# A change to a kernel

A Trainium2 kernel in Tile for eight cores. Each change is traced through the code before it is run; then its result is given, and at the end why.

## The inputs

From the reference program:

~~~python
kernel_name = 'mk_xattn_ffn_d1_seqx_r8_828e6c'
~~~

The reference program's inputs, by name, type and shape, before any split over the cores:

~~~text
x: bfloat16 [64, 128, 128]
ctx_768: bfloat16 [64, 77, 96]
L0_xattn_q_w: bfloat16 [128, 128]
L0_xattn_q_b: bfloat16 [128]
L0_xattn_kv_w: bfloat16 [96, 256]
L0_xattn_kv_b: bfloat16 [256]
L0_xattn_proj_w: bfloat16 [128, 128]
L0_xattn_proj_b: bfloat16 [128]
L0_ffn_gamma: bfloat16 [128]
L0_ffn_beta: bfloat16 [128]
L0_ffn_router_w: bfloat16 [8, 128]
L0_ffn_W1: bfloat16 [8, 128, 512]
L0_ffn_W2: bfloat16 [8, 512, 128]
~~~

## The kernel

This version passes the check below.

~~~python
import numpy as np
from concourse import mybir, bass
import concourse.tile as tile
SH = ("core_a", "core_b", "hbm")
def input_shard_spec():
    return {"x": (SH, None, None), "ctx_768": (SH, None, None)}
def kernel(tc, ins, outs):
    nc = tc.nc
    bf = mybir.dt.bfloat16
    f32 = mybir.dt.float32
    AF = mybir.ActivationFunctionType
    OP = mybir.AluOpType
    AX = mybir.AxisListType
    x, ctx = ins["x"], ins["ctx_768"]
    out = outs[0]
    B, N, D, M, C, H, E, F = 8, 128, 128, 77, 96, 16, 8, 512
    scale = 8.0 ** -0.5
    p = np.arange(128)
    mk = np.zeros((128, 4 + 4 * M), np.float32)
    for j in range(4):
        mk[:, j] = ((p // 8) % 4 == j)
        mk[:, 4 + j * M:4 + (j + 1) * M] = ((p % 32) == j)[:, None]
    mk_d = nc.inline_tensor(mk)
    from contextlib import ExitStack
    with ExitStack() as st:
        cp = st.enter_context(tc.sbuf_pool(name="cp", bufs=1))
        wk = st.enter_context(tc.sbuf_pool(name="wk", bufs=2))
        ps = st.enter_context(tc.psum_pool(name="ps", bufs=1))
        def pA(name):
            return ps.tile([128, 2, 512], f32, name=name, tag="A", bufs=3)
        def pS(name, tag, dt=f32):
            return ps.tile([128, 512 if dt == f32 else 1024], dt, name=name, tag=tag, bufs=1)
        xs = cp.tile([128, B, D], bf, name="xs")
        cs = cp.tile([M, B, C], bf, name="cs")
        qw = cp.tile([D, D], bf, name="qw")
        kvw = cp.tile([C + 1, 2 * D], bf, name="kvw")
        cols = cp.tile([128, 3], bf, name="cols")
        mkt = cp.tile([128, 4 + 4 * M], bf, name="mkt")
        pb = cp.tile([128, D], bf, name="pb")
        pw = cp.tile([D, D], bf, name="pw")
        rw = cp.tile([E, D], bf, name="rw")
        w1 = cp.tile([D, E, F], bf, name="w1")
        w2 = cp.tile([128, E, 4, D], bf, name="w2")
        xr = x[:, :, :].rearrange("b n d -> n b d")
        cr = ctx[:, :, :].rearrange("b m c -> m b c")
        w1r = ins["L0_ffn_W1"][:, :, :].rearrange("e d f -> d e f")
        w2r = ins["L0_ffn_W2"][:, :, :].rearrange("e (c f) d -> f e c d", f=128)
        nc.sync.dma_start(out=xs[:, 0:2], in_=xr[:, 0:2])
        nc.scalar.dma_start(out=cs[:, 0:4], in_=cr[:, 0:4])
        nc.sync.dma_start(out=kvw[0:C], in_=ins["L0_xattn_kv_w"][:, :])
        nc.scalar.dma_start(out=kvw[C:C + 1], in_=ins["L0_xattn_kv_b"][:].unsqueeze(0))
        nc.sync.dma_start(out=qw[:], in_=ins["L0_xattn_q_w"][:, :])
        nc.scalar.dma_start(out=cols[:, 0:1], in_=ins["L0_xattn_q_b"][:].unsqueeze(1))
        nc.gpsimd.dma_start(out=mkt[:], in_=mk_d[:, :])
        nc.sync.dma_start(out=xs[:, 2:8], in_=xr[:, 2:8])
        nc.sync.dma_start(out=cs[:, 4:8], in_=cr[:, 4:8])
        nc.sync.dma_start(out=cols[:, 1:2], in_=ins["L0_ffn_gamma"][:].unsqueeze(1))
        nc.sync.dma_start(out=cols[:, 2:3], in_=ins["L0_ffn_beta"][:].unsqueeze(1))
        nc.sync.dma_start(out=pb[:], in_=ins["L0_xattn_proj_b"][:].unsqueeze(0).to_broadcast([128, D]))
        nc.sync.dma_start(out=pw[:], in_=ins["L0_xattn_proj_w"][:, :])
        nc.sync.dma_start(out=rw[:], in_=ins["L0_ffn_router_w"][:, :])
        for e0 in range(0, E, 4):
            nc.sync.dma_start(out=w1[:, e0:e0 + 4], in_=w1r[:, e0:e0 + 4])
            for e in range(e0, e0 + 4):
                nc.sync.dma_start(out=w2[:, e], in_=w2r[:, e])
        idf = cp.tile([128, 128], f32, name="idf")
        nc.gpsimd.memset(idf[:], 0.0)
        nc.gpsimd.affine_select(out=idf[:], in_=idf[:], compare_op=OP.not_equal, fill=1.0, base=0,
                                pattern=[[-1, 128]], channel_multiplier=1)
        idb = cp.tile([128, 128], bf, name="idb")
        nc.gpsimd.tensor_copy(idb[:], idf[:])
        nh = cp.tile([128, 4], f32, name="nh")
        nc.gpsimd.memset(nh[:], -0.5)
        dummy = cp.tile([128, 1], f32, name="dummy")
        nc.scalar.activation(dummy[:], nh[:, 0:1], AF.Exp)
        ctxT = cp.tile([C + 1, B * M], bf, name="ctxT")
        nc.gpsimd.memset(ctxT[C:C + 1, :], 1.0)
        qbs = cp.tile([128, 1], f32, name="qbs")
        nc.gpsimd.tensor_scalar(qbs[:], cols[:, 0:1], scale, None, op0=OP.mult)
        mkf = cp.tile([128, 4], f32, name="mkf")
        nc.gpsimd.tensor_copy(mkf[:], mkt[:, 0:4])
        v9 = cp.tile([M, B, H, 9], bf, name="v9")
        nc.gpsimd.memset(v9[:, :, :, 8:9], 1.0)
        mx = cp.tile([128, 2, 4, 32], bf, name="mx")
        nc.gpsimd.memset(mx[:], 0.0)
        ebase = cp.tile([128, 4 * E], f32, name="ebase")
        nc.gpsimd.memset(ebase[:], float(np.exp(1.0 / 1.5)))
        st1 = cp.tile([128, B, 6], f32, name="st1")
        mv1 = cp.tile([128, B, 2], f32, name="mv1")
        r1 = cp.tile([128, B], f32, name="r1")
        xn = cp.tile([128, B, D], bf, name="xn")
        xnT = cp.tile([D, B * N], bf, name="xnT")
        qT = cp.tile([128, B * N], bf, name="qT")
        kT = cp.tile([128, B, M], bf, name="kT")
        kb = cp.tile([128, B, 4, M], bf, name="kb")
        def stage_ln(g):
            pr = slice(2 * g, 2 * g + 2)
            for b in (2 * g, 2 * g + 1):
                nc.vector.bn_stats(st1[:, b], xs[:, b])
                nc.vector.bn_aggr(mv1[:, b], st1[:, b])
            nc.vector.tensor_scalar(r1[:, pr], mv1[:, pr, 1], 1e-5, None, op0=OP.add)
            nc.gpsimd.tensor_tensor(r1[:, pr], r1[:, pr], nh[:, 0:2], op=OP.pow)
            for b in (2 * g, 2 * g + 1):
                nc.vector.tensor_scalar(xn[:, b], xs[:, b], mv1[:, b, 0:1], r1[:, b:b + 1], op0=OP.subtract, op1=OP.mult)
        def stage_q(g, tag):
            tp = pS("tp", tag, bf)
            for i in range(2):
                nc.tensor.transpose(tp[:, i * 128:(i + 1) * 128], xn[:, 2 * g + i], idb[:])
            cols_ = slice(g * 256, (g + 1) * 256)
            nc.scalar.copy(xnT[:, cols_], tp[:, 0:256])
            qp = pS("qp", tag)
            nc.tensor.matmul(qp[:, 0:256], lhsT=qw[:], rhs=xnT[:, cols_], start=True, stop=True)
            nc.scalar.activation(qT[:, cols_], qp[:, 0:256], AF.Identity, bias=qbs[:, 0:1], scale=scale)
        def stage_kv(g, tags, eng):
            ctp = pS("ctp", tags[0], bf)
            for b in range(4):
                nc.tensor.transpose(ctp[0:C, b * 78:b * 78 + M], cs[:, 4 * g + b], idb[0:M, 0:M])
            nc.vector.tensor_copy(ctxT[0:C, g * 4 * M:(g + 1) * 4 * M].rearrange("c (b m) -> c b m", m=M),
                                  ctp[0:C, 0:312].rearrange("c (b m) -> c b m", m=78)[:, :, 0:M])
            kp = pS("kp", tags[1])
            nc.tensor.matmul(kp[:, 0:4 * M], lhsT=kvw[:, 0:D], rhs=ctxT[:, g * 4 * M:(g + 1) * 4 * M], start=True, stop=True)
            nc.vector.tensor_copy(kT[:, 4 * g:4 * g + 4], kp[:, 0:4 * M].rearrange("p (b m) -> p b m", m=M))
            for j in range(4):
                eng.tensor_scalar(kb[:, 4 * g:4 * g + 4, j], kT[:, 4 * g:4 * g + 4], mkf[:, j:j + 1], None, op0=OP.mult)
            vp = pS("vp", tags[0])
            for b in range(4):
                nc.tensor.matmul(vp[0:M, b * 128:(b + 1) * 128], lhsT=ctxT[:, (4 * g + b) * M:(4 * g + b + 1) * M],
                                 rhs=kvw[:, D:2 * D], start=True, stop=True)
            nc.scalar.copy(v9[:, 4 * g:4 * g + 4, :, 0:8], vp[0:M, :].rearrange("m (b h d) -> m b h d", h=H, d=8))
        xb = cp.tile([128, B, D], f32, name="xb")
        x1 = cp.tile([128, B, D], f32, name="x1")
        st2 = cp.tile([128, B, 6], f32, name="st2")
        mv2 = cp.tile([128, B, 2], f32, name="mv2")
        ra = cp.tile([128, B, 4], f32, name="ra")
        zs = cp.tile([128, B, D], f32, name="zs")
        res = cp.tile([128, B, D], f32, name="res")
        nbf = cp.tile([D, B * N], bf, name="nbf")
        lg = cp.tile([128, B, E], f32, name="lg")
        S_of, nm_of, P_of, O_of, on_of, ot_of, nf_of = {}, {}, {}, {}, {}, {}, {}
        def s_mm(b, u):
            S = pA("S")
            S_of[b, u] = S
            for gg in range(2):
                g = 2 * u + gg
                nc.tensor.matmul(S[:, gg, 0:4 * M], lhsT=qT[32 * g:32 * g + 32, b * 128:(b + 1) * 128],
                                 rhs=kb[32 * g:32 * g + 32, b].rearrange("p j m -> p (j m)"), start=True, stop=True)
            nc.vector.tensor_reduce(mx[:, b % 2, 2 * u:2 * u + 2, 0:4], S[:, :, 0:4 * M].rearrange("p g (j m) -> p g j m", m=M),
                                    op=OP.max, axis=AX.X, negate=True)
        def nm_t(b):
            S = S_of[b, 1]
            nc.tensor.matmul(S[:, 1, 320:448], lhsT=mx[:, b % 2].rearrange("p g j -> p (g j)"), rhs=idb[:], start=True, stop=True)
            nm = wk.tile([128, 128], bf, name="nm")
            nc.scalar.copy(nm[:], S[:, 1, 320:448])
            nm_of[b] = nm
        def t_mm(b, u):
            T = pA("T")
            bs = slice(b * 128, (b + 1) * 128)
            nm = nm_of[b]
            for j in range(4):
                for gg in range(2):
                    g = 2 * u + gg
                    nc.tensor.matmul(T[0:M, gg, j * 128:(j + 1) * 128], lhsT=kb[32 * g:32 * g + 32, b, j],
                                     rhs=qT[32 * g:32 * g + 32, bs], start=True, stop=False)
                for gg in range(2):
                    g = 2 * u + gg
                    nc.tensor.matmul(T[0:M, gg, j * 128:(j + 1) * 128], lhsT=mkt[32 * g:32 * g + 32, 4 + j * M:4 + (j + 1) * M],
                                     rhs=nm[32 * g:32 * g + 32, :], start=False, stop=True)
            P = wk.tile([M, 2, 512], bf, name="P", bufs=3)
            nc.scalar.activation(P[:], T[0:M], AF.Exp)
            P_of[b, u] = P
        def pv(b, u):
            if u == 0:
                O_of[b] = pS("O", "O")
            O, P = O_of[b], P_of[b, u]
            for gg in range(2):
                for j in range(4):
                    h = (2 * u + gg) * 4 + j
                    nc.tensor.matmul(O[:, h * 9:(h + 1) * 9], lhsT=P[:, gg, j * 128:(j + 1) * 128], rhs=v9[:, b, h],
                                     start=True, stop=True)
        def norm(b):
            Ov = O_of[b][:, 0:144].rearrange("p (h d) -> p h d", d=9)
            rec = wk.tile([128, H, 1], f32, name="rec")
            nc.vector.reciprocal(rec[:], Ov[:, :, 8:9])
            on = wk.tile([128, H, 8], bf, name="on")
            nc.vector.tensor_tensor(on[:], Ov[:, :, 0:8], rec[:].to_broadcast([128, H, 8]), op=OP.mult)
            on_of[b] = on
        def o_t(b):
            otp = pS("otp", "M", bf)
            nc.tensor.transpose(otp[:, 0:128], on_of[b][:].rearrange("p h d -> p (h d)"), idb[:])
            ot = wk.tile([128, 128], bf, name="ot")
            nc.scalar.copy(ot[:], otp[:, 0:128])
            ot_of[b] = ot
        def proj(b):
            pp = pS("pp", "M")
            nc.tensor.matmul(pp[:, 0:128], lhsT=ot_of[b][:], rhs=pw[:], start=True, stop=True)
            nc.vector.tensor_tensor(x1[:, b], pp[:, 0:128], xb[:, b], op=OP.add)
            nc.vector.bn_stats(st2[:, b], x1[:, b])
            nc.vector.bn_aggr(mv2[:, b], st2[:, b])
            nc.gpsimd.tensor_scalar(ra[:, b, 0:1], mv2[:, b, 1:2], 1e-5, None, op0=OP.add)
            nc.gpsimd.tensor_scalar(ra[:, b, 1:2], mv2[:, b, 1:2], 1.0 + 1e-5, 1e-10, op0=OP.mult, op1=OP.add)
            nc.gpsimd.tensor_tensor(ra[:, b, 2:4], ra[:, b, 0:2], nh[:, 0:2], op=OP.pow)
        def zscale(b):
            nc.vector.tensor_scalar(zs[:, b], x1[:, b], mv2[:, b, 0:1], ra[:, b, 3:4], op0=OP.subtract, op1=OP.mult)
            z = wk.tile([128, D], f32, name="z")
            nc.gpsimd.tensor_scalar(z[:], x1[:, b], mv2[:, b, 0:1], ra[:, b, 2:3], op0=OP.subtract, op1=OP.mult)
            nc.gpsimd.tensor_tensor(res[:, b], z[:], x1[:, b], op=OP.add)
        def z_t(b):
            ztp = pS("ztp", "M")
            nc.tensor.transpose(ztp[:, 0:128], zs[:, b], idf[:])
            nc.scalar.activation(nbf[:, b * 128:(b + 1) * 128], ztp[:, 0:128], AF.Identity, scale=gam, bias=bet)
            nf = wk.tile([128, 128], f32, name="nf")
            nc.vector.tensor_scalar(nf[:], ztp[:, 0:128], gam, bet, op0=OP.mult, op1=OP.add)
            nf_of[b] = nf
        m8 = cp.tile([128, B, 8], f32, name="m8")
        def logit(b):
            lp = pS("lp", "M")
            nc.tensor.matmul(lp[:, 0:E], lhsT=nf_of[b][:], rhs=rwT[:], start=True, stop=True)
            nc.vector.tensor_copy(lg[:, b], lp[:, 0:E])
            nc.vector.max(m8[:, b], lg[:, b])
        le = cp.tile([128, B, E], f32, name="le")
        sm = cp.tile([128, B, 1], f32, name="sm")
        sel = cp.tile([128, B, E], f32, name="sel")
        wd = cp.tile([128, B, E], f32, name="wd")
        def router(g):
            q = slice(4 * g, 4 * g + 4)
            nc.gpsimd.tensor_tensor(le[:, q], lg[:, q], m8[:, q, 0:1].to_broadcast([128, 4, E]), op=OP.subtract)
            nc.gpsimd.tensor_tensor(le[:, q], ebase[:].rearrange("p (b e) -> p b e", e=E), le[:, q], op=OP.pow)
            nc.vector.tensor_tensor(sel[:, q], lg[:, q], m8[:, q, 1:2].to_broadcast([128, 4, E]), op=OP.is_ge)
            nc.vector.tensor_reduce(sm[:, q], le[:, q], op=OP.add, axis=AX.X)
            nc.vector.reciprocal(sm[:, q], sm[:, q])
            nc.vector.tensor_tensor(sel[:, q], sel[:, q], sm[:, q].to_broadcast([128, 4, E]), op=OP.mult)
            nc.vector.tensor_tensor(wd[:, q], le[:, q], sel[:, q], op=OP.mult)
        every = cp.tile([128, 2, 8, 512], bf, name="every")
        yb = cp.tile([128, 2, 512], bf, name="yb")
        hs_of = {}
        def mm1(g, e):
            hs = wk.tile([128, 4, 512], bf, name="hs", bufs=3)
            for c2 in range(2):
                hp = pA("hp")
                for c in range(2):
                    nc.tensor.matmul(hp[:, c], lhsT=w1[:, e, (2 * c2 + c) * 128:(2 * c2 + c + 1) * 128],
                                     rhs=nbf[:, g * 512:(g + 1) * 512], start=True, stop=True)
                nc.scalar.activation(hs[:, 2 * c2:2 * c2 + 2], hp[:], AF.Silu)
            hs_of[g, e] = hs
        def mm2(g, e):
            hs = hs_of[g, e]
            yp = pS("yp", "MO"[e % 2])
            for t in range(4):
                for c in range(4):
                    nc.tensor.matmul(yp[:, t * 128:(t + 1) * 128], lhsT=hs[:, c, t * 128:(t + 1) * 128], rhs=w2[:, e, c],
                                     start=(c == 0), stop=(c == 3))
            for t in range(4):
                b = 4 * g + t
                o = res[:, b] if e < E - 1 else yb[:, g, t * 128:(t + 1) * 128]
                nc.vector.scalar_tensor_tensor(o, yp[:, t * 128:(t + 1) * 128], wd[:, b, e:e + 1], res[:, b], op0=OP.mult, op1=OP.add)
        def finish(g):
            with tc.collective(replica_groups=[list(range(8))], shared_outs=[every[:, g]], sems=1) as cc:
                inc = cc.remote_dma_broadcast_einops(every[:, g], yb[:, g], remote_sem=cc.sems[0], repeat="R p f -> S p R f")
                cc.wait_inc(cc.sems[0], inc, acquire=[every[:, g]])
            ov = out[:, :, :].rearrange("(r b) n d -> b n r d", r=8)
            for t in range(4):
                eng = nc.sync if t % 2 == 0 else nc.scalar
                eng.dma_start(out=ov[4 * g + t], in_=every[:, g, :, t * 128:(t + 1) * 128])
        stage_ln(0)
        stage_kv(0, "OM", nc.vector)
        stage_q(0, "O")
        s_mm(0, 0)
        s_mm(0, 1)
        stage_ln(1)
        nm_t(0)
        s_mm(1, 0)
        colf = cp.tile([128, 3], f32, name="colf")
        nc.gpsimd.tensor_copy(colf[:], cols[:])
        gam, bet = colf[:, 1:2], colf[:, 2:3]
        nc.gpsimd.tensor_tensor(xb[:], xs[:], pb[:].unsqueeze(1).to_broadcast([128, B, D]), op=OP.add)
        rwf = cp.tile([E, D], f32, name="rwf")
        rwT = cp.tile([D, E], f32, name="rwT")
        for b in range(B + 1):
            if b < B:
                t_mm(b, 0)
            if b + 1 < B:
                s_mm(b + 1, 1)
            if b > 0:
                pv(b - 1, 1)
                norm(b - 1)
            if b > 1:
                zscale(b - 2)
            if b == 0:
                stage_q(1, "M")
            if b == 1:
                stage_q(2, "M")
            if b == 3:
                stage_q(3, "M")
            if b < B:
                t_mm(b, 1)
            if b + 1 < B:
                nm_t(b + 1)
            if b > 1:
                z_t(b - 2)
            if b + 2 < B:
                s_mm(b + 2, 0)
            if b > 0:
                o_t(b - 1)
            if b < B:
                pv(b, 0)
            if b > 1:
                logit(b - 2)
            if b > 0:
                proj(b - 1)
            if b == 0:
                stage_ln(2)
                nc.gpsimd.tensor_copy(rwf[:], rw[:])
                rp = pS("rp", "M")
                nc.tensor.transpose(rp[:, 0:E], rwf[:], idf[0:E, 0:E])
                nc.vector.tensor_copy(rwT[:], rp[:, 0:E])
            if b == 1:
                stage_kv(1, "MM", nc.gpsimd)
                stage_ln(3)
            if b == 5:
                router(0)
        zscale(B - 1)
        mm1(0, 0)
        z_t(B - 1)
        mm1(0, 1)
        logit(B - 1)
        router(1)
        seq = [(g, e) for g in range(2) for e in range(E)]
        for k in range(2, len(seq) + 2):
            if k < len(seq):
                mm1(*seq[k])
            mm2(*seq[k - 2])
            if seq[k - 2][1] == E - 1:
                finish(seq[k - 2][0])
~~~

## The check

Each version is built for the chip and then run in the instruction-level simulator with its race detector on. The run must end, and the outputs must be finite and agree with the reference within bounds. A version can fail by a data race, a semaphore race, a deadlock, NaN or inf, wrong values, a read of memory that it has not written, or a refusal by the build. The simulator fills memory that was never written with NaN and refuses most reads of bytes that still belong to an earlier tile. Tile gives a tile its slot at its first write; tiles of one tag take their slots in the order in which the code first writes them, while other ready work may be reordered; a deadlock over slots is found when the kernel is built.

## Change 1, to the kernel above

~~~diff
--- before.py
+++ after.py
@@ -1,4 +1,5 @@
 import numpy as np
+import ml_dtypes
 from concourse import mybir, bass
 import concourse.tile as tile
 SH = ("core_a", "core_b", "hbm")
@@ -16,16 +17,22 @@
     B, N, D, M, C, H, E, F = 8, 128, 128, 77, 96, 16, 8, 512
     scale = 8.0 ** -0.5
     p = np.arange(128)
-    mk = np.zeros((128, 4 + 4 * M), np.float32)
+    mk = np.zeros((128, 4 * M + 128), np.float32)
+    mf = np.zeros((128, 4 + 128), np.float32)
     for j in range(4):
-        mk[:, j] = ((p // 8) % 4 == j)
-        mk[:, 4 + j * M:4 + (j + 1) * M] = ((p % 32) == j)[:, None]
-    mk_d = nc.inline_tensor(mk)
+        mk[:, j * M:(j + 1) * M] = ((p % 32) == j)[:, None]
+        mf[:, j] = ((p // 8) % 4 == j)
+    mk[:, 4 * M:] = np.eye(128)
+    mf[:, 4:] = np.eye(128)
+    mk_d = nc.inline_tensor(mk.astype(ml_dtypes.bfloat16))
+    mf_d = nc.inline_tensor(mf)
     from contextlib import ExitStack
     with ExitStack() as st:
         cp = st.enter_context(tc.sbuf_pool(name="cp", bufs=1))
         wk = st.enter_context(tc.sbuf_pool(name="wk", bufs=2))
         ps = st.enter_context(tc.psum_pool(name="ps", bufs=1))
+        ET = mybir.EngineType
+        st.enter_context(tc.manual_schedule(engines={ET.PE, ET.Activation, ET.DVE, ET.Pool, ET.SP}))
         def pA(name):
             return ps.tile([128, 2, 512], f32, name=name, tag="A", bufs=3)
         def pS(name, tag, dt=f32):
@@ -35,7 +42,8 @@
         qw = cp.tile([D, D], bf, name="qw")
         kvw = cp.tile([C + 1, 2 * D], bf, name="kvw")
         cols = cp.tile([128, 3], bf, name="cols")
-        mkt = cp.tile([128, 4 + 4 * M], bf, name="mkt")
+        mkt = cp.tile([128, 4 * M + 128], bf, name="mkt")
+        mft = cp.tile([128, 4 + 128], f32, name="mft")
         pb = cp.tile([128, D], bf, name="pb")
         pw = cp.tile([D, D], bf, name="pw")
         rw = cp.tile([E, D], bf, name="rw")
@@ -47,44 +55,39 @@
         w2r = ins["L0_ffn_W2"][:, :, :].rearrange("e (c f) d -> f e c d", f=128)
         nc.sync.dma_start(out=xs[:, 0:2], in_=xr[:, 0:2])
         nc.scalar.dma_start(out=cs[:, 0:4], in_=cr[:, 0:4])
-        nc.sync.dma_start(out=kvw[0:C], in_=ins["L0_xattn_kv_w"][:, :])
+        nc.sync.dma_start(out=mkt[:], in_=mk_d[:, :])
+        nc.scalar.dma_start(out=kvw[0:C], in_=ins["L0_xattn_kv_w"][:, :])
+        nc.sync.dma_start(out=qw[:], in_=ins["L0_xattn_q_w"][:, :])
         nc.scalar.dma_start(out=kvw[C:C + 1], in_=ins["L0_xattn_kv_b"][:].unsqueeze(0))
-        nc.sync.dma_start(out=qw[:], in_=ins["L0_xattn_q_w"][:, :])
-        nc.scalar.dma_start(out=cols[:, 0:1], in_=ins["L0_xattn_q_b"][:].unsqueeze(1))
-        nc.gpsimd.dma_start(out=mkt[:], in_=mk_d[:, :])
         nc.sync.dma_start(out=xs[:, 2:8], in_=xr[:, 2:8])
+        nc.scalar.dma_start(out=mft[:], in_=mf_d[:, :])
+        nc.sync.dma_start(out=cols[:, 0:1], in_=ins["L0_xattn_q_b"][:].unsqueeze(1))
         nc.sync.dma_start(out=cs[:, 4:8], in_=cr[:, 4:8])
+        nc.sync.dma_start(out=pw[:], in_=ins["L0_xattn_proj_w"][:, :])
+        nc.sync.dma_start(out=pb[:], in_=ins["L0_xattn_proj_b"][:].unsqueeze(0).to_broadcast([128, D]))
         nc.sync.dma_start(out=cols[:, 1:2], in_=ins["L0_ffn_gamma"][:].unsqueeze(1))
         nc.sync.dma_start(out=cols[:, 2:3], in_=ins["L0_ffn_beta"][:].unsqueeze(1))
-        nc.sync.dma_start(out=pb[:], in_=ins["L0_xattn_proj_b"][:].unsqueeze(0).to_broadcast([128, D]))
-        nc.sync.dma_start(out=pw[:], in_=ins["L0_xattn_proj_w"][:, :])
         nc.sync.dma_start(out=rw[:], in_=ins["L0_ffn_router_w"][:, :])
         for e0 in range(0, E, 4):
             nc.sync.dma_start(out=w1[:, e0:e0 + 4], in_=w1r[:, e0:e0 + 4])
             for e in range(e0, e0 + 4):
                 nc.sync.dma_start(out=w2[:, e], in_=w2r[:, e])
-        idf = cp.tile([128, 128], f32, name="idf")
-        nc.gpsimd.memset(idf[:], 0.0)
-        nc.gpsimd.affine_select(out=idf[:], in_=idf[:], compare_op=OP.not_equal, fill=1.0, base=0,
-                                pattern=[[-1, 128]], channel_multiplier=1)
-        idb = cp.tile([128, 128], bf, name="idb")
-        nc.gpsimd.tensor_copy(idb[:], idf[:])
+        idb = mkt[:, 4 * M:4 * M + 128]
+        idf = mft[:, 4:132]
         nh = cp.tile([128, 4], f32, name="nh")
         nc.gpsimd.memset(nh[:], -0.5)
         dummy = cp.tile([128, 1], f32, name="dummy")
         nc.scalar.activation(dummy[:], nh[:, 0:1], AF.Exp)
+        mx = cp.tile([128, 3, 4, 32], bf, name="mx")
         ctxT = cp.tile([C + 1, B * M], bf, name="ctxT")
-        nc.gpsimd.memset(ctxT[C:C + 1, :], 1.0)
+        v9 = cp.tile([M, B, H, 9], bf, name="v9")
+        ebase = cp.tile([128, 4 * E], f32, name="ebase")
         qbs = cp.tile([128, 1], f32, name="qbs")
-        nc.gpsimd.tensor_scalar(qbs[:], cols[:, 0:1], scale, None, op0=OP.mult)
-        mkf = cp.tile([128, 4], f32, name="mkf")
-        nc.gpsimd.tensor_copy(mkf[:], mkt[:, 0:4])
-        v9 = cp.tile([M, B, H, 9], bf, name="v9")
-        nc.gpsimd.memset(v9[:, :, :, 8:9], 1.0)
-        mx = cp.tile([128, 2, 4, 32], bf, name="mx")
-        nc.gpsimd.memset(mx[:], 0.0)
-        ebase = cp.tile([128, 4 * E], f32, name="ebase")
-        nc.gpsimd.memset(ebase[:], float(np.exp(1.0 / 1.5)))
+        colf = cp.tile([128, 2], f32, name="colf")
+        gam, bet = colf[:, 0:1], colf[:, 1:2]
+        rwf = cp.tile([E, D], f32, name="rwf")
+        rwT = cp.tile([D, E], f32, name="rwT")
+        xb = cp.tile([128, B, D], f32, name="xb")
         st1 = cp.tile([128, B, 6], f32, name="st1")
         mv1 = cp.tile([128, B, 2], f32, name="mv1")
         r1 = cp.tile([128, B], f32, name="r1")
@@ -93,45 +96,50 @@
         qT = cp.tile([128, B * N], bf, name="qT")
         kT = cp.tile([128, B, M], bf, name="kT")
         kb = cp.tile([128, B, 4, M], bf, name="kb")
-        def stage_ln(g):
+        def ln_stats(g):
             pr = slice(2 * g, 2 * g + 2)
             for b in (2 * g, 2 * g + 1):
                 nc.vector.bn_stats(st1[:, b], xs[:, b])
                 nc.vector.bn_aggr(mv1[:, b], st1[:, b])
             nc.vector.tensor_scalar(r1[:, pr], mv1[:, pr, 1], 1e-5, None, op0=OP.add)
             nc.gpsimd.tensor_tensor(r1[:, pr], r1[:, pr], nh[:, 0:2], op=OP.pow)
+        def ln_apply(g):
             for b in (2 * g, 2 * g + 1):
                 nc.vector.tensor_scalar(xn[:, b], xs[:, b], mv1[:, b, 0:1], r1[:, b:b + 1], op0=OP.subtract, op1=OP.mult)
-        def stage_q(g, tag):
+        def q_t(g, tag):
             tp = pS("tp", tag, bf)
             for i in range(2):
-                nc.tensor.transpose(tp[:, i * 128:(i + 1) * 128], xn[:, 2 * g + i], idb[:])
+                nc.tensor.transpose(tp[:, i * 128:(i + 1) * 128], xn[:, 2 * g + i], idb)
+            nc.scalar.copy(xnT[:, g * 256:(g + 1) * 256], tp[:, 0:256])
+        def q_mm(g, tag):
             cols_ = slice(g * 256, (g + 1) * 256)
-            nc.scalar.copy(xnT[:, cols_], tp[:, 0:256])
             qp = pS("qp", tag)
             nc.tensor.matmul(qp[:, 0:256], lhsT=qw[:], rhs=xnT[:, cols_], start=True, stop=True)
             nc.scalar.activation(qT[:, cols_], qp[:, 0:256], AF.Identity, bias=qbs[:, 0:1], scale=scale)
-        def stage_kv(g, tags, eng):
-            ctp = pS("ctp", tags[0], bf)
-            for b in range(4):
-                nc.tensor.transpose(ctp[0:C, b * 78:b * 78 + M], cs[:, 4 * g + b], idb[0:M, 0:M])
-            nc.vector.tensor_copy(ctxT[0:C, g * 4 * M:(g + 1) * 4 * M].rearrange("c (b m) -> c b m", m=M),
-                                  ctp[0:C, 0:312].rearrange("c (b m) -> c b m", m=78)[:, :, 0:M])
-            kp = pS("kp", tags[1])
-            nc.tensor.matmul(kp[:, 0:4 * M], lhsT=kvw[:, 0:D], rhs=ctxT[:, g * 4 * M:(g + 1) * 4 * M], start=True, stop=True)
-            nc.vector.tensor_copy(kT[:, 4 * g:4 * g + 4], kp[:, 0:4 * M].rearrange("p (b m) -> p b m", m=M))
+        def c_t(g, tag):
+            ctp = pS("ctp", tag, bf)
+            for i in range(2):
+                nc.tensor.transpose(ctp[0:C, i * 78:i * 78 + M], cs[:, 2 * g + i], idb[0:M, 0:M])
+            nc.vector.tensor_copy(ctxT[0:C, g * 2 * M:(g + 1) * 2 * M].rearrange("c (b m) -> c b m", m=M),
+                                  ctp[0:C, 0:156].rearrange("c (b m) -> c b m", m=78)[:, :, 0:M])
+        def k_mm(g, tag):
+            kp = pS("kp", tag)
+            nc.tensor.matmul(kp[:, 0:2 * M], lhsT=kvw[:, 0:D], rhs=ctxT[:, g * 2 * M:(g + 1) * 2 * M], start=True, stop=True)
+            kv_ = kT[:, 2 * g:2 * g + 2]
+            nc.vector.tensor_copy(kv_, kp[:, 0:2 * M].rearrange("p (b m) -> p b m", m=M))
             for j in range(4):
-                eng.tensor_scalar(kb[:, 4 * g:4 * g + 4, j], kT[:, 4 * g:4 * g + 4], mkf[:, j:j + 1], None, op0=OP.mult)
-            vp = pS("vp", tags[0])
-            for b in range(4):
-                nc.tensor.matmul(vp[0:M, b * 128:(b + 1) * 128], lhsT=ctxT[:, (4 * g + b) * M:(4 * g + b + 1) * M],
+                nc.vector.tensor_scalar(kb[:, 2 * g:2 * g + 2, j], kv_, mft[:, j:j + 1], None, op0=OP.mult)
+        def v_mm(g, tag):
+            vp = pS("vp", tag)
+            for i in range(2):
+                nc.tensor.matmul(vp[0:M, i * 128:(i + 1) * 128], lhsT=ctxT[:, (2 * g + i) * M:(2 * g + i + 1) * M],
                                  rhs=kvw[:, D:2 * D], start=True, stop=True)
-            nc.scalar.copy(v9[:, 4 * g:4 * g + 4, :, 0:8], vp[0:M, :].rearrange("m (b h d) -> m b h d", h=H, d=8))
-        xb = cp.tile([128, B, D], f32, name="xb")
+            nc.scalar.copy(v9[:, 2 * g:2 * g + 2, :, 0:8], vp[0:M, 0:256].rearrange("m (b h d) -> m b h d", h=H, d=8))
         x1 = cp.tile([128, B, D], f32, name="x1")
         st2 = cp.tile([128, B, 6], f32, name="st2")
         mv2 = cp.tile([128, B, 2], f32, name="mv2")
-        ra = cp.tile([128, B, 4], f32, name="ra")
+        va = cp.tile([128, 4, 2, 2], f32, name="va")
+        ra = cp.tile([128, 4, 2, 2], f32, name="ra")
         zs = cp.tile([128, B, D], f32, name="zs")
         res = cp.tile([128, B, D], f32, name="res")
         nbf = cp.tile([D, B * N], bf, name="nbf")
@@ -144,11 +152,13 @@
                 g = 2 * u + gg
                 nc.tensor.matmul(S[:, gg, 0:4 * M], lhsT=qT[32 * g:32 * g + 32, b * 128:(b + 1) * 128],
                                  rhs=kb[32 * g:32 * g + 32, b].rearrange("p j m -> p (j m)"), start=True, stop=True)
-            nc.vector.tensor_reduce(mx[:, b % 2, 2 * u:2 * u + 2, 0:4], S[:, :, 0:4 * M].rearrange("p g (j m) -> p g j m", m=M),
+        def s_max(b, u):
+            S = S_of[b, u]
+            nc.vector.tensor_reduce(mx[:, b % 3, 2 * u:2 * u + 2, 0:4], S[:, :, 0:4 * M].rearrange("p g (j m) -> p g j m", m=M),
                                     op=OP.max, axis=AX.X, negate=True)
         def nm_t(b):
             S = S_of[b, 1]
-            nc.tensor.matmul(S[:, 1, 320:448], lhsT=mx[:, b % 2].rearrange("p g j -> p (g j)"), rhs=idb[:], start=True, stop=True)
+            nc.tensor.matmul(S[:, 1, 320:448], lhsT=mx[:, b % 3].rearrange("p g j -> p (g j)"), rhs=idb, start=True, stop=True)
             nm = wk.tile([128, 128], bf, name="nm")
             nc.scalar.copy(nm[:], S[:, 1, 320:448])
             nm_of[b] = nm
@@ -163,68 +173,85 @@
                                      rhs=qT[32 * g:32 * g + 32, bs], start=True, stop=False)
                 for gg in range(2):
                     g = 2 * u + gg
-                    nc.tensor.matmul(T[0:M, gg, j * 128:(j + 1) * 128], lhsT=mkt[32 * g:32 * g + 32, 4 + j * M:4 + (j + 1) * M],
+                    nc.tensor.matmul(T[0:M, gg, j * 128:(j + 1) * 128], lhsT=mkt[32 * g:32 * g + 32, j * M:(j + 1) * M],
                                      rhs=nm[32 * g:32 * g + 32, :], start=False, stop=True)
             P = wk.tile([M, 2, 512], bf, name="P", bufs=3)
             nc.scalar.activation(P[:], T[0:M], AF.Exp)
             P_of[b, u] = P
         def pv(b, u):
-            if u == 0:
-                O_of[b] = pS("O", "O")
-            O, P = O_of[b], P_of[b, u]
+            if b % 2 == 0 and u == 0:
+                O_of[b // 2] = pS("O", "O")
+            O, P = O_of[b // 2], P_of[b, u]
             for gg in range(2):
                 for j in range(4):
                     h = (2 * u + gg) * 4 + j
-                    nc.tensor.matmul(O[:, h * 9:(h + 1) * 9], lhsT=P[:, gg, j * 128:(j + 1) * 128], rhs=v9[:, b, h],
+                    c0 = (b % 2) * 144 + h * 9
+                    nc.tensor.matmul(O[:, c0:c0 + 9], lhsT=P[:, gg, j * 128:(j + 1) * 128], rhs=v9[:, b, h],
                                      start=True, stop=True)
-        def norm(b):
-            Ov = O_of[b][:, 0:144].rearrange("p (h d) -> p h d", d=9)
-            rec = wk.tile([128, H, 1], f32, name="rec")
+            for i in range(0):
+                nc.tensor.matmul(O[:, 288:512], lhsT=idb, rhs=xs[:].rearrange("p b d -> p (b d)")[:, 0:224], start=True, stop=True)
+        def norm(p):
+            Ov = O_of[p][:, 0:288].rearrange("p (h d) -> p h d", d=9)
+            rec = wk.tile([128, 2 * H, 1], f32, name="rec")
             nc.vector.reciprocal(rec[:], Ov[:, :, 8:9])
-            on = wk.tile([128, H, 8], bf, name="on")
-            nc.vector.tensor_tensor(on[:], Ov[:, :, 0:8], rec[:].to_broadcast([128, H, 8]), op=OP.mult)
-            on_of[b] = on
-        def o_t(b):
+            on = wk.tile([128, 2 * H, 8], bf, name="on")
+            nc.vector.tensor_tensor(on[:], Ov[:, :, 0:8], rec[:].to_broadcast([128, 2 * H, 8]), op=OP.mult)
+            on_of[p] = on
+        def o_t(p):
             otp = pS("otp", "M", bf)
-            nc.tensor.transpose(otp[:, 0:128], on_of[b][:].rearrange("p h d -> p (h d)"), idb[:])
-            ot = wk.tile([128, 128], bf, name="ot")
-            nc.scalar.copy(ot[:], otp[:, 0:128])
-            ot_of[b] = ot
-        def proj(b):
+            on = on_of[p][:].rearrange("p h d -> p (h d)")
+            for i in range(2):
+                nc.tensor.transpose(otp[:, i * 128:(i + 1) * 128], on[:, i * 128:(i + 1) * 128], idb)
+            ot = wk.tile([128, 256], bf, name="ot")
+            nc.scalar.copy(ot[:], otp[:, 0:256])
+            ot_of[p] = ot
+        def proj(p):
+            pr = slice(2 * p, 2 * p + 2)
             pp = pS("pp", "M")
-            nc.tensor.matmul(pp[:, 0:128], lhsT=ot_of[b][:], rhs=pw[:], start=True, stop=True)
-            nc.vector.tensor_tensor(x1[:, b], pp[:, 0:128], xb[:, b], op=OP.add)
-            nc.vector.bn_stats(st2[:, b], x1[:, b])
-            nc.vector.bn_aggr(mv2[:, b], st2[:, b])
-            nc.gpsimd.tensor_scalar(ra[:, b, 0:1], mv2[:, b, 1:2], 1e-5, None, op0=OP.add)
-            nc.gpsimd.tensor_scalar(ra[:, b, 1:2], mv2[:, b, 1:2], 1.0 + 1e-5, 1e-10, op0=OP.mult, op1=OP.add)
-            nc.gpsimd.tensor_tensor(ra[:, b, 2:4], ra[:, b, 0:2], nh[:, 0:2], op=OP.pow)
-        def zscale(b):
-            nc.vector.tensor_scalar(zs[:, b], x1[:, b], mv2[:, b, 0:1], ra[:, b, 3:4], op0=OP.subtract, op1=OP.mult)
-            z = wk.tile([128, D], f32, name="z")
-            nc.gpsimd.tensor_scalar(z[:], x1[:, b], mv2[:, b, 0:1], ra[:, b, 2:3], op0=OP.subtract, op1=OP.mult)
-            nc.gpsimd.tensor_tensor(res[:, b], z[:], x1[:, b], op=OP.add)
-        def z_t(b):
+            for i in range(2):
+                nc.tensor.matmul(pp[:, i * 128:(i + 1) * 128], lhsT=ot_of[p][:, i * 128:(i + 1) * 128], rhs=pw[:], start=True, stop=True)
+            nc.vector.tensor_tensor(x1[:, pr], pp[:, 0:256].rearrange("p (b d) -> p b d", d=D), xb[:, pr], op=OP.add)
+            for b in (2 * p, 2 * p + 1):
+                nc.vector.bn_stats(st2[:, b], x1[:, b])
+                nc.vector.bn_aggr(mv2[:, b], st2[:, b])
+            nc.vector.tensor_scalar(va[:, p, :, 0], mv2[:, pr, 1], 1e-5, None, op0=OP.add)
+            nc.vector.tensor_scalar(va[:, p, :, 1], mv2[:, pr, 1], 1.0 + 1e-5, 1e-10, op0=OP.mult, op1=OP.add)
+            nc.gpsimd.tensor_tensor(ra[:, p].rearrange("p b k -> p (b k)"), va[:, p].rearrange("p b k -> p (b k)"), nh[:], op=OP.pow)
+            for i in range(2):
+                b = 2 * p + i
+                z = wk.tile([128, D], f32, name="z")
+                nc.gpsimd.tensor_scalar(z[:], x1[:, b], mv2[:, b, 0:1], ra[:, p, i, 0:1], op0=OP.subtract, op1=OP.mult)
+                nc.gpsimd.tensor_tensor(res[:, b], z[:], x1[:, b], op=OP.add)
+        def zscale(p):
+            for i in range(2):
+                b = 2 * p + i
+                nc.vector.tensor_scalar(zs[:, b], x1[:, b], mv2[:, b, 0:1], ra[:, p, i, 1:2], op0=OP.subtract, op1=OP.mult)
+        def z_t(p):
             ztp = pS("ztp", "M")
-            nc.tensor.transpose(ztp[:, 0:128], zs[:, b], idf[:])
-            nc.scalar.activation(nbf[:, b * 128:(b + 1) * 128], ztp[:, 0:128], AF.Identity, scale=gam, bias=bet)
-            nf = wk.tile([128, 128], f32, name="nf")
-            nc.vector.tensor_scalar(nf[:], ztp[:, 0:128], gam, bet, op0=OP.mult, op1=OP.add)
-            nf_of[b] = nf
+            for i in range(2):
+                nc.tensor.transpose(ztp[:, i * 128:(i + 1) * 128], zs[:, 2 * p + i], idf)
+            nf = wk.tile([128, 256], f32, name="nf")
+            nc.vector.tensor_scalar(nf[:], ztp[:, 0:256], gam, bet, op0=OP.mult, op1=OP.add)
+            nc.scalar.copy(nbf[:, p * 256:(p + 1) * 256], nf[:])
+            nf_of[p] = nf
         m8 = cp.tile([128, B, 8], f32, name="m8")
-        def logit(b):
+        def logit(p):
             lp = pS("lp", "M")
-            nc.tensor.matmul(lp[:, 0:E], lhsT=nf_of[b][:], rhs=rwT[:], start=True, stop=True)
-            nc.vector.tensor_copy(lg[:, b], lp[:, 0:E])
-            nc.vector.max(m8[:, b], lg[:, b])
+            for i in range(2):
+                nc.tensor.matmul(lp[:, i * E:(i + 1) * E], lhsT=nf_of[p][:, i * 128:(i + 1) * 128], rhs=rwT[:], start=True, stop=True)
+            nc.vector.tensor_copy(lg[:, 2 * p:2 * p + 2], lp[:, 0:2 * E].rearrange("p (b e) -> p b e", e=E))
+            for b in (2 * p, 2 * p + 1):
+                nc.vector.max(m8[:, b], lg[:, b])
         le = cp.tile([128, B, E], f32, name="le")
         sm = cp.tile([128, B, 1], f32, name="sm")
         sel = cp.tile([128, B, E], f32, name="sel")
         wd = cp.tile([128, B, E], f32, name="wd")
-        def router(g):
+        def router_a(g):
             q = slice(4 * g, 4 * g + 4)
             nc.gpsimd.tensor_tensor(le[:, q], lg[:, q], m8[:, q, 0:1].to_broadcast([128, 4, E]), op=OP.subtract)
             nc.gpsimd.tensor_tensor(le[:, q], ebase[:].rearrange("p (b e) -> p b e", e=E), le[:, q], op=OP.pow)
+        def router_b(g):
+            q = slice(4 * g, 4 * g + 4)
             nc.vector.tensor_tensor(sel[:, q], lg[:, q], m8[:, q, 1:2].to_broadcast([128, 4, E]), op=OP.is_ge)
             nc.vector.tensor_reduce(sm[:, q], le[:, q], op=OP.add, axis=AX.X)
             nc.vector.reciprocal(sm[:, q], sm[:, q])
@@ -244,7 +271,7 @@
             hs_of[g, e] = hs
         def mm2(g, e):
             hs = hs_of[g, e]
-            yp = pS("yp", "MO"[e % 2])
+            yp = pS("yp", "OM"[e % 2])
             for t in range(4):
                 for c in range(4):
                     nc.tensor.matmul(yp[:, t * 128:(t + 1) * 128], lhsT=hs[:, c, t * 128:(t + 1) * 128], rhs=w2[:, e, c],
@@ -261,73 +288,107 @@
             for t in range(4):
                 eng = nc.sync if t % 2 == 0 else nc.scalar
                 eng.dma_start(out=ov[4 * g + t], in_=every[:, g, :, t * 128:(t + 1) * 128])
-        stage_ln(0)
-        stage_kv(0, "OM", nc.vector)
-        stage_q(0, "O")
+        ln_stats(0)
+        nc.gpsimd.memset(ctxT[C:C + 1, :], 1.0)
+        c_t(0, "O")
+        ln_apply(0)
+        q_t(0, "M")
+        k_mm(0, "O")
+        nc.gpsimd.tensor_scalar(qbs[:], cols[:, 0:1], scale, None, op0=OP.mult)
+        q_mm(0, "M")
+        nc.gpsimd.memset(mx[:], 0.0)
+        nc.gpsimd.memset(v9[:, :, :, 8:9], 1.0)
         s_mm(0, 0)
         s_mm(0, 1)
-        stage_ln(1)
+        v_mm(0, "O")
+        s_max(0, 0)
+        s_mm(1, 0)
+        s_max(0, 1)
         nm_t(0)
-        s_mm(1, 0)
-        colf = cp.tile([128, 3], f32, name="colf")
-        nc.gpsimd.tensor_copy(colf[:], cols[:])
-        gam, bet = colf[:, 1:2], colf[:, 2:3]
-        nc.gpsimd.tensor_tensor(xb[:], xs[:], pb[:].unsqueeze(1).to_broadcast([128, B, D]), op=OP.add)
-        rwf = cp.tile([E, D], f32, name="rwf")
-        rwT = cp.tile([D, E], f32, name="rwT")
+        ln_stats(1)
+        s_max(1, 0)
+        s_mm(1, 1)
+        c_t(1, "O")
+        ln_apply(1)
+        nc.gpsimd.tensor_copy(colf[:], cols[:, 1:3])
+        nc.gpsimd.tensor_copy(rwf[:], rw[:])
         for b in range(B + 1):
+            if b + 1 < B:
+                if b == 0:
+                    s_max(1, 1)
+                nm_t(b + 1)
             if b < B:
                 t_mm(b, 0)
-            if b + 1 < B:
-                s_mm(b + 1, 1)
-            if b > 0:
-                pv(b - 1, 1)
-                norm(b - 1)
-            if b > 1:
-                zscale(b - 2)
             if b == 0:
-                stage_q(1, "M")
-            if b == 1:
-                stage_q(2, "M")
-            if b == 3:
-                stage_q(3, "M")
-            if b < B:
-                t_mm(b, 1)
-            if b + 1 < B:
-                nm_t(b + 1)
-            if b > 1:
-                z_t(b - 2)
+                k_mm(1, "O")
+                q_t(1, "M")
+                q_mm(1, "M")
+                v_mm(1, "O")
             if b + 2 < B:
                 s_mm(b + 2, 0)
             if b > 0:
-                o_t(b - 1)
+                pv(b - 1, 1)
+            if b + 2 < B:
+                s_max(b + 2, 0)
+            if b > 0 and b % 2 == 0:
+                norm(b // 2 - 1)
+            if b >= 4 and b % 2 == 0:
+                zscale(b // 2 - 2)
+                z_t(b // 2 - 2)
+            if b >= 3 and b % 2 == 1:
+                proj((b - 3) // 2)
+            if b == 0:
+                nc.gpsimd.tensor_tensor(xb[:], xs[:], pb[:].unsqueeze(1).to_broadcast([128, B, D]), op=OP.add)
+                nc.gpsimd.memset(ebase[:], float(np.exp(1.0 / 1.5)))
+            if b in (0, 2):
+                ln_stats(b // 2 + 2)
+            if b < B:
+                t_mm(b, 1)
+            if b + 2 < B:
+                s_mm(b + 2, 1)
             if b < B:
                 pv(b, 0)
-            if b > 1:
-                logit(b - 2)
-            if b > 0:
-                proj(b - 1)
-            if b == 0:
-                stage_ln(2)
-                nc.gpsimd.tensor_copy(rwf[:], rw[:])
+            if b + 2 < B:
+                s_max(b + 2, 1)
+            if b in (0, 2):
+                c_t(b // 2 + 2, "M")
+                ln_apply(b // 2 + 2)
+            if b == 2:
+                o_t(0)
+            if b >= 4 and b % 2 == 0:
+                o_t(b // 2 - 1)
+            if b in (1, 3):
+                g = (b + 3) // 2
+                k_mm(g, "M")
+                q_t(g, "M")
+                q_mm(g, "M")
+                v_mm(g, "M")
+            if b == 2:
                 rp = pS("rp", "M")
                 nc.tensor.transpose(rp[:, 0:E], rwf[:], idf[0:E, 0:E])
                 nc.vector.tensor_copy(rwT[:], rp[:, 0:E])
-            if b == 1:
-                stage_kv(1, "MM", nc.gpsimd)
-                stage_ln(3)
-            if b == 5:
-                router(0)
-        zscale(B - 1)
+            if b >= 5 and b % 2 == 1:
+                logit((b - 5) // 2)
+            if b == 7:
+                router_a(0)
         mm1(0, 0)
-        z_t(B - 1)
         mm1(0, 1)
-        logit(B - 1)
-        router(1)
+        proj(3)
+        router_b(0)
+        mm2(0, 0)
+        mm1(0, 2)
+        zscale(3)
+        z_t(3)
+        mm2(0, 1)
+        mm1(0, 3)
+        logit(3)
+        router_a(1)
+        router_b(1)
+        mm2(0, 2)
         seq = [(g, e) for g in range(2) for e in range(E)]
-        for k in range(2, len(seq) + 2):
+        for k in range(4, len(seq) + 1):
             if k < len(seq):
                 mm1(*seq[k])
-            mm2(*seq[k - 2])
-            if seq[k - 2][1] == E - 1:
-                finish(seq[k - 2][0])
+            mm2(*seq[k - 1])
+            if seq[k - 1][1] == E - 1:
+                finish(seq[k - 1][0])
~~~

### Trace

1. The diff, hunk by hunk.
   - Constants: `mk` becomes bf16 [128, 436] (four masks and an identity), and `mf` is f32 [128, 132].
   - `tc.manual_schedule` over five engines.
   - `mkt` is resized, `mft` is new, the DMAs are reordered, and `idb`/`idf` become slices.
   - `mx` goes from 2 to 3 slots. `colf` has 2 columns. `mkf` is removed.
   - LN, q and kv stages are split into batch pairs, with PSUM tags O and M.
   - `s_max` is split from `s_mm`.
   - `O`, `norm`, `o_t`, `proj`, `zscale`, `z_t` and `logit` are per pair, with `va` new and `ra` reshaped.
   - `router` is split into `router_a` and `router_b`. The `yp` tags are swapped to "OM".
   - The main loop and the tail are rewritten.

2. Constants. `mkt` columns j*77..(j+1)*77 are the masks and 308..435 the identity. `t_mm` reads `mkt[..., j * M:(j + 1) * M]`, and `idb = mkt[:, 4 * M:4 * M + 128]`, which agree. `mft[:, j:j + 1]` holds the head mask, and `idf` is columns 4..131. Both DMAs now move equal dtypes, so the HWDGE no-cast rule is met. `colf` copies `cols[:, 1:3]`, so gamma is column 0 and beta column 1, matching `gam` and `bet`.

3. PSUM capacity: A has 3 slots of two banks, and O and M take one bank each, which makes 8. The pair `O` uses columns 0..287 of 512. Its matmuls are single start/stop groups at `(b % 2) * 144 + h * 9`, so a later first matmul that clears bits harms no finished data (the Trainium skill's PSUM page: bits are cleared, not data). The `range(0)` loop emits nothing.

4. Do A slots close a cycle under fixed order?
   - S(0,0), S(0,1) and S(1,0) fill the three.
   - S(1,1) needs S(0,0), freed by `s_max(0, 0)`, written earlier.
   - T(0,0) needs S(0,1), freed by the `nm_t(0)` copy. S(2,0) needs S(1,0), freed by `s_max(1, 0)`.
   - T(0,1) needs S(1,1), freed by the `nm_t(1)` copy. S(2,1) needs T(0,0), freed by its Exp.
   - At b=1, T(1,0) takes S(2,0) after `s_max(2, 0)`, S(3,0) takes T(0,1), and T(1,1) takes S(2,1) after `nm_t(2)`.
   - Each release is written ahead of its claimant, so there is no cycle.

5. The O tag: ctp, kp, vp for g=0, the same for g=1, then O pair 0 at `pv(0, 0)`. Pair 0 ends with `pv(1, 1)` at b=2, then `norm(0)`, then `pv(2, 0)` claims the slot. At b=8, `norm(3)` frees it for `mm2(0, 0)`. The order closes.

6. The M tag:
   - b=0: q_t, q_mm, c_t(2).
   - b=1: k, q_t, q, v for g=2.
   - b=2: c_t(3), o_t(0), rp.
   - b=3: proj(0), then k, q_t, q, v for g=3.
   - b=4: z_t(0), o_t(1). b=5: proj(1), logit.
   - b=8: z_t(2), o_t(3). Tail: pp(3), ztp(3), yp(0,1), lp(3).
   - Each reader is written ahead of the next claimant.

7. Rotating SBUF. `nm` has two buffers: nm(2) is written at b=1 after `t_mm(0, 1)` of b=0. `P` has three: P(1,1) reuses P(0,0), read by `pv(0, 0)` at b=0. `mx[:, b % 3]`: `s_max(3, 0)` at b=1 reuses slot 0, last read by `nm_t(0)` before the loop. `hs` has three: hs(0,3) follows `mm2(0, 0)`. All close in order, with Tile placing the semaphores.

8. K and q supply: `s_mm(2, 0)` at b=0 follows `k_mm(1, "O")` and `q_mm(1, "M")`. `s_mm(4, 0)` at b=2 uses g=2, made at b=1. `s_mm(6, 0)` at b=4 uses g=3, made at b=3. These are written first.

9. Pair coverage over `range(B + 1)`, b = 0..8.
   - `norm(b // 2 - 1)` at 2, 4, 6, 8 gives 0..3.
   - `o_t`: b=2 gives 0, then 4, 6, 8 give 1, 2, 3.
   - `proj((b - 3) // 2)` at 3, 5, 7 gives 0, 1, 2, and the tail has `proj(3)`.
   - `zscale`/`z_t` at 4, 6, 8 give 0, 1, 2, and the tail has 3.
   - `logit((b - 5) // 2)` under `if b >= 5 and b % 2 == 1` at 5 and 7 gives 0 and 1.
   - The tail has only `logit(3)`.
   - Is pair 2 reached elsewhere? It would need b=9, and the loop ends at 8. No other call is printed, so `logit(2)` never runs.

10. Who else writes its outputs? `lg[:, 2 * p:2 * p + 2]` and `m8[:, b]` are written only in `logit`. For p=2 that is `lg[:, 4:6]` and `m8[:, 4:6]`, in a single-buffer pool with no memset on either tile. The original called `logit(b - 2)` for b=2..8 and then `logit(B - 1)`, covering all eight batches.

11. Who reads them? `router_a(1)` has q = 4..7: `tensor_tensor(le[:, q], lg[:, q], m8[:, q, 0:1]...)`. Batches 6 and 7 come from `logit(3)`; batches 4 and 5 are unwritten. The simulator's fill makes them NaN, so `le[:, 4:6]` is NaN, and so are the pow, `sm` and `wd[:, 4:6]`. `mm2(1, e)` multiplies by `wd[:, b, e:e + 1]` and adds, carrying NaN into `res`, `yb` and `out`. `lg` and `m8` are partly written, so each has its slot; the bytes were simply never stored by this kernel.

12. Remaining places. `router_a(0)` at b=7 reads batches 0..3 after `logit(1)`, which is complete. `mm1(0, 0)` reads `nbf[:, 0:512]`, written by z_t(0) and z_t(1). `mm1(1, 0)` comes after `z_t(3)`. `va` is fully written in both k columns before the pow, whose [128, 4] shapes match `nh`. `finish` is unchanged.

13. Weighing: slots, banks and orders close, and no operand is found illegal. The missing pair-2 logit is certain on every schedule. It is first met as NaN in the Pool subtract of `router_a(1)`. A never-written read is the cause, but the filled memory shows it as NaN on the way to the output. The forecast is NaN, with the unwritten-read class as the nearer alternative.

Verdict before the run: it produces NaN or inf (chance of passing: 3 in 100).

### Result

The version read memory that it had not written, or went out of bounds.

~~~text
concourse.bass_interp.WorkerFailure: Worker process crashed during simulation: 1 (exit code 1), 2 (exit code 1), 3 (exit code 1), 4 (exit code 1), 5 (exit code 1), 6 (exit code 1), 7 (exit code 1), 8 (exit code 1)
Worker 1 raised RuntimeError: Attempt to read data for sbuf tensor lg_173 (id: 45) accessed memory that's partially uninitialized
(The other workers' errors are in this exception's `raised`, and on stderr.)
~~~

## Trying a fix

Steps 9 to 11 found it: `lg_173` is the tile `lg`, partially uninitialized because `logit(2)` is never called and batches 4 and 5 stay unwritten when batches 4..7 are read. One call after `z_t(2)` and before `router_a(1)` also fills `m8`.

~~~diff
--- before.py
+++ after.py
@@ -374,4 +374,5 @@
         mm1(0, 0)
         mm1(0, 1)
+        logit(2)
         proj(3)
         router_b(0)
~~~

The call follows `z_t(2)` at b=8, so `nf_of[2]` exists, and precedes `z_t(3)`, which reuses only the buffer of pair 1. On tag M, `lp` comes after `otp` of `o_t(3)`, whose copy is already written, and before `pp` of `proj(3)`, so no cycle over slots forms. All eight batches of `lg` and `m8` are then stored. The remaining risk is a second fault hidden behind the first, such as a tail ordering or tolerance fault. Chance of passing: 88 in 100.

The patched version passed the check.

The run confirms that the one added call removes the refused read and that no second fault stood behind it; the patched version was not run on a chip. The patch cures the fault and undoes no part of the change. It fixes the pair-2 work ahead of `proj(3)` on the M tag and in the engines' order. A place after `router_b(0)` would also precede `router_a(1)`.

## Why change 1 failed

The rule that decides the case is the check's own: a read of memory that the version has not written can fail as such, and the run stopped there instead of carrying NaN onward. Before the change, one `logit` call per batch protected these lines.

By the code a chip would be harmed too: leftover SBUF bytes would act as router logits for batches 4 and 5. That was not run.

The trace in hindsight. The forecast outcome, NaN, was not what occurred; the cause was reached exactly. Step 9 decided it, and steps 10 and 11 rightly named the unwritten slices and their reader.

Step 11 is false in "The simulator's fill makes them NaN, so `le[:, 4:6]` is NaN": the run refused the partly uninitialized read of `lg`, so NaN was not carried to the output. Step 13 is false in "first met as NaN in the Pool subtract" and "the filled memory shows it as NaN": the error is the read itself, and the message names the tile but not the instruction. `is_ge` in `router_b(1)` reads the same slice of `lg` on the Vector engine, so the first reader is only likely to be the subtract. Step 1 is loose about the LN and q stages: `stage_ln` and `stage_q` already worked on pairs of batches, and only the kv stage went from four batches to two.

The result settles step 13's doubt between NaN and an unwritten read. The trace named no second fault, and the patched version showed none.

To carry over. When a per-batch stage is regrouped into pairs and its calls are split between a loop and a hand-written tail, list every index each stage receives. A skipped index leaves part of a tile unwritten, and a later read spanning that part can be refused outright before any NaN spreads.
